# Low-rank products of samples 2 and 3 moved to the paired form, with shared bank bookkeeping for every pair

A Trainium2 kernel in raw Bass, reviewed for correctness before it was run.

## The reference

~~~python
import numpy as np
import jax
import jax.numpy as jnp
def _softmax(x, axis=-1):
    return jax.nn.softmax(x, axis=axis)
def _gelu(x):
    return jax.nn.gelu(x, approximate=True)
def _silu(x):
    return jax.nn.silu(x)
def _sigmoid(x):
    return jax.nn.sigmoid(x)
def _layernorm(x, axis=-1, eps=1e-05):
    m = jnp.mean(x, axis=axis, keepdims=True)
    v = jnp.var(x, axis=axis, keepdims=True)
    return (x - m) / jnp.sqrt(v + eps)
def _scatter_add(tgt, idx, src, axis=0):
    return tgt.at[idx].add(src)
def _segment_sum(src, seg, n):
    return jax.ops.segment_sum(src, seg, n)
kernel_name = 'mk_cond_resid_d2_seqx_r4_ebd33e'
def setup_inputs(seed: int=0):
    np.random.seed(seed)
    _w = jnp.asarray
    def _rec_inputs():
        import jax
        import jax.numpy as jnp
        _rk = jax.random.key(seed)
        x = 7.22e-05 + 1 * jax.random.normal(jax.random.fold_in(_rk, 1), (8, 512, 256), jnp.float32)
        _lenS = 512 - jax.random.randint(jax.random.fold_in(_rk, 7), (8,), 0, max(1, 512 // 4) + 1, jnp.int32)
        _lenS2 = 512 - jax.random.randint(jax.random.fold_in(_rk, 8), (8,), 0, max(1, 512 // 4) + 1, jnp.int32)
        cond_8 = jax.random.uniform(jax.random.fold_in(_rk, 11), (8, 8), jnp.float32, 0.0, 0.999837)
        return (x, cond_8)
    x, cond_8 = _rec_inputs()
    def _L0_cond_setup():
        import jax, jax.numpy as jnp
        import numpy as np
        key = jax.random.key(seed)
        k1, k2, k3, k4, k5 = jax.random.split(key, 5)
        B, N, T, O, G = (32, 64, 256, 256, 8)
        x = jax.random.normal(k1, (B, N, T), dtype=jnp.float32)
        y = jax.random.uniform(k2, (B, G), dtype=jnp.float32)
        weight = jax.random.normal(k3, (G, O, T), dtype=jnp.float32) * (1.0 / np.sqrt(T))
        mask = jax.random.uniform(k4, (O, T), dtype=jnp.float32)
        bias = jax.random.normal(k5, (O,), dtype=jnp.float32)
        return {'x': x, 'y': y, 'weight': weight, 'mask': mask, 'bias': bias}
    _L0_cond_all = _L0_cond_setup()
    _L0_cond_in = {k: v for k, v in _L0_cond_all.items() if k in ('weight', 'mask', 'bias')}
    del _L0_cond_all
    def _L1_cond_setup():
        import jax, jax.numpy as jnp
        import numpy as np
        R = 16
        ALPHA = 32.0
        SCALING = ALPHA / R
        key = jax.random.key(seed)
        ks = jax.random.split(key, 6)
        B, T, C, O, E = (16, 375, 256, 256, 8)
        x = jax.random.normal(ks[0], (B, T, C), dtype=jnp.float32)
        w = jax.random.uniform(ks[1], (B, E), dtype=jnp.float32)
        W_base = jax.random.normal(ks[2], (O, C), dtype=jnp.float32) * 0.02
        b_base = jax.random.normal(ks[3], (O,), dtype=jnp.float32) * 0.02
        As = jax.random.normal(ks[4], (E, R, C), dtype=jnp.float32) * 0.02
        Bs = jax.random.normal(ks[5], (E, O, R), dtype=jnp.float32) * 0.02
        return {'x': x, 'w': w, 'W_base': W_base, 'b_base': b_base, 'As': As, 'Bs': Bs}
    _L1_cond_all = _L1_cond_setup()
    _L1_cond_in = {k: v for k, v in _L1_cond_all.items() if k in ('W_base', 'b_base', 'As', 'Bs')}
    del _L1_cond_all
    return {'x': x, 'cond_8': cond_8, 'L0_cond_weight': _L0_cond_in['weight'], 'L0_cond_mask': _L0_cond_in['mask'], 'L0_cond_bias': _L0_cond_in['bias'], 'L1_cond_W_base': _L1_cond_in['W_base'], 'L1_cond_b_base': _L1_cond_in['b_base'], 'L1_cond_As': _L1_cond_in['As'], 'L1_cond_Bs': _L1_cond_in['Bs']}
def reference(x, cond_8, L0_cond_weight, L0_cond_mask, L0_cond_bias, L1_cond_W_base, L1_cond_b_base, L1_cond_As, L1_cond_Bs):
    import jax
    import jax.numpy as jnp
    def _L0_cond_ref(x, y, weight, mask, bias):
        import jax, jax.numpy as jnp
        import numpy as np
        masked_w = weight * mask[None, :, :]
        w_bot = jnp.einsum('bg,got->bot', y, masked_w)
        return jnp.einsum('bnt,bot->bno', x, w_bot) + bias
    def _L1_cond_ref(x, w, W_base, b_base, As, Bs):
        import jax, jax.numpy as jnp
        import numpy as np
        R = 16
        ALPHA = 32.0
        SCALING = ALPHA / R
        out = jnp.einsum('btc,oc->bto', x, W_base) + b_base
        h = jnp.einsum('btc,erc->bter', x, As)
        lora = jnp.einsum('bter,eor,be->bto', h, Bs, w)
        return out + lora * SCALING
    x = x + _L0_cond_ref(x, cond_8, L0_cond_weight, L0_cond_mask, L0_cond_bias)
    x = x + _L1_cond_ref(x, cond_8, L1_cond_W_base, L1_cond_b_base, L1_cond_As, L1_cond_Bs)
    return x
_drawn_inputs = setup_inputs
def setup_inputs(seed=0):
    import zlib
    import numpy as np
    out = dict(_drawn_inputs(seed))
    spreads = {}
    factors = {'L1_cond_b_base': 5.545}
    for name, (base, spread) in spreads.items():
        noise = np.random.default_rng([zlib.crc32(name.encode()), seed]).standard_normal(out[name].shape)
        drawn = base * np.exp(spread * noise) if base else spread * noise
        out[name] = jnp.asarray(drawn.astype(out[name].dtype))
    for name, factor in factors.items():
        out[name] = (out[name] * factor).astype(out[name].dtype)
    return out
~~~

## The kernel before

This version passed the check below.

~~~python
import concourse.bass as bass
from concourse import mybir
from contextlib import ExitStack
def conditional_residual_kernel(nc: bass.Bass, head: bass.AP, rest: bass.AP, packs: bass.AP, factors_A: bass.AP,
                                factors_B: bass.AP,
                                base: bass.AP, rows: bass.AP, xT: bass.AP, outT: bass.AP):
    f32 = mybir.dt.float32
    f32r = mybir.dt.float32r
    bf16 = mybir.dt.bfloat16
    ALU = mybir.AluOpType
    ACT = mybir.ActivationFunctionType
    P = 128
    NB, _, XW = xT.shape
    NT = 2
    TOK = XW // NT
    C = base.shape[1] // NT
    H = P
    NG = 8
    TB = P // NG
    KQ = 2
    TQ = KQ * TB
    NQ = C // TQ
    MIXW = P
    EXPW = KQ * C
    PACKW = EXPW + NT * TQ
    SCALING = 32.0 / 16
    SINGLE = 4
    XBUF = 4
    W1BUF = 4
    WARM = 28
    assert packs.shape == (NQ - 1, P, PACKW)
    OB0, OB1, OA, OBT = NB, NB + NT, NB + 2 * NT, NB + 2 * NT + C
    cut = MIXW + C
    with ExitStack() as ctx:
        def sb(name, shape, dt=f32):
            return ctx.enter_context(nc.sbuf_tensor(name, shape, dt))
        def pb(name, shape):
            return ctx.enter_context(nc.psum_tensor(name, shape, f32))
        def sem(name):
            return ctx.enter_context(nc.semaphore(name))
        packs_sb = sb("packs_sb", [P, MIXW + NQ * PACKW])
        mix = packs_sb[:, 0:MIXW]
        def pack(q):
            at = MIXW + q * PACKW
            return (packs_sb[:, at:at + EXPW].rearrange("p (k c) -> p k c", k=KQ),
                    packs_sb[:, at + EXPW:at + PACKW].rearrange("p (j t) -> p j t", j=NT))
        lora_sb = sb("lora_sb", [P, OBT + C])
        cond_er = lora_sb[:, 0:NB]
        bias0 = lora_sb[:, OB0:OB0 + NT]
        bias1 = lora_sb[:, OB1:OB1 + NT]
        A_er = lora_sb[:, OA:OA + C]
        B_er = lora_sb[:, OBT:OBT + C]
        base_sb = sb("base_sb", [P, NT, C])
        rows_sb = sb("rows_sb", [P, NT + 1, C])
        base_rows = rows_sb[:, 0:NT, :]
        bias0_row = rows_sb[:, NT, :]
        x_sb = sb("x_sb", [P, NB, NT, TOK])
        warm = sb("warm", [P, 128], bf16)
        table_sb = sb("table_sb", [P, 1])
        ident = sb("ident", [P, P])
        row_products = sb("row_products", [P, C])
        A_bias0 = sb("A_bias0", [P, 1])
        bias_sum = sb("bias_sum", [P, NT])
        base_bias0 = sb("base_bias0", [P, NT])
        low_bias = sb("low_bias", [P, NB])
        bias_sb = sb("bias_sb", [P, NT, NB])
        A_hi = sb("A_hi", [P, C], f32r)
        A_lo = sb("A_lo", [P, C], f32r)
        B_hi = sb("B_hi", [P, NB, C], f32r)
        B_lo = sb("B_lo", [P, NB, C], f32r)
        W1 = sb("W1", [P, W1BUF, NT, C])
        W1_hi = sb("W1_hi", [P, W1BUF, NT, C], f32r)
        W1_lo = sb("W1_lo", [P, W1BUF, NT, C], f32r)
        W0 = sb("W0", [P, NB, NT, C])
        W0_hi = sb("W0_hi", [P, 2, NT, C], f32r)
        W0_lo = sb("W0_lo", [P, 2, NT, C], f32r)
        M_hi = sb("M_hi", [P, 2, NT, C], f32r)
        M_lo = sb("M_lo", [P, 2, NT, C], f32r)
        def diagonal(b):
            return W0[:, b].rearrange("p j (k c) -> p (j k) c", k=NT)[:, 0:2 * NT:NT + 1, :]
        x_hi = sb("x_hi", [P, XBUF, NT, TOK], f32r)
        x_lo = sb("x_lo", [P, XBUF, NT, TOK], f32r)
        out_sb = sb("out_sb", [P, 2, NT, TOK])
        ps_out = [pb(f"ps_out{i}", [P, TOK]) for i in range(2 * NT)]
        ps_merge = [pb(f"ps_merge{i}", [P, NT, C]) for i in range(2)]
        ps_lora = [pb(f"ps_lora{i}", [P, NT, C]) for i in range(2)]
        ps_mix = ps_out
        ps_first = ps_lora + ps_merge
        ps_last = ps_lora[0][:, 0, :]
        ps_bias = ps_out[3][:, 0:NT * NB].rearrange("p (j b) -> p j b", j=NT)
        ps_row = ps_out[3][:, C:2 * C]
        mix_in, lora_arrived, base_in, rows_in = sem("mix_in"), sem("lora_arrived"), sem("base_in"), sem("rows_in")
        B_arrived = sem("B_arrived")
        pack_in = [sem(f"pack_in{q}") for q in range(NQ)]
        x_in = [sem(f"x_in{b}") for b in range(NB)]
        warm_set, ident_zero, ident_done = sem("warm_set"), sem("ident_zero"), sem("ident_done")
        base_done, dots_done, low_done, fixed_done = sem("base_done"), sem("dots_done"), sem("low_done"), sem("fixed_done")
        row_done, bias_mm, bias_done, bhi_done, blo_done = sem("row_done"), sem("bias_mm"), sem("bias_done"), sem("bhi_done"), sem("blo_done")
        ahi_done, alo_done = sem("ahi_done"), sem("alo_done")
        lora_mm, w1_done, w1hi_done, w1lo_done = sem("lora_mm"), sem("w1_done"), sem("w1hi_done"), sem("w1lo_done")
        mix_mm, w0_done, w0hi_done, w0lo_done = sem("mix_mm"), sem("w0_done"), sem("w0hi_done"), sem("w0lo_done")
        ramp_hi, ramp_first, ramp_lo = sem("ramp_hi"), sem("ramp_first"), sem("ramp_lo")
        eye_first, eye_second, eye_done = sem("eye_first"), sem("eye_second"), sem("eye_done")
        merge_mm, mhi_done, mlo_done = sem("merge_mm"), sem("mhi_done"), sem("mlo_done")
        xhi_done, xlo_done = sem("xhi_done"), sem("xlo_done")
        apply_mm = sem("apply_mm")
        out_done = [sem(f"out_done{j}") for j in range(NT)]
        last_done = sem("last_done")
        stored = [[sem(f"stored{i}{j}") for j in range(NT)] for i in range(2)]
        block = ctx.enter_context(nc.Block())
        @block.sync
        def _(sp):
            sp.dma_start(lora_sb[:, 0:OBT], factors_A).then_inc(lora_arrived, 16)
            sp.dma_start(packs_sb[:, 0:cut], head).then_inc(mix_in, 16)
            sp.dma_start(packs_sb[:, cut:MIXW + PACKW], rest).then_inc(pack_in[0], 16)
            for q in range(1, NQ):
                at = MIXW + q * PACKW
                sp.dma_start(packs_sb[:, at:at + PACKW], packs[q - 1]).then_inc(pack_in[q], 16)
            for b in range(NB):
                sp.dma_start(x_sb[:, b], xT[b].rearrange("p (j n) -> p j n", j=NT)).then_inc(x_in[b], 16)
                if b == 0:
                    sp.dma_start(rows_sb[:, :, :], rows.rearrange("p (j c) -> p j c", j=NT + 1)).then_inc(rows_in, 16)
            for b in range(NB):
                for j in range(NT):
                    if b < NB - 1 or j < NT - 1:
                        sp.wait_ge(out_done[j], b + 1)
                        sp.dma_start(outT[b, j], out_sb[:, b % 2, j, :]).then_inc(stored[b % 2][j], 16)
            sp.wait_ge(last_done, 1)
            sp.dma_start(outT[NB - 1, 1, :, 0:TOK // 2],
                         out_sb[:, 1, 1, 0:TOK // 2]).then_inc(stored[1][1], 16)
            sp.wait_ge(out_done[1], NB)
            sp.dma_start(outT[NB - 1, 1, :, TOK // 2:TOK],
                         out_sb[:, 1, 1, TOK // 2:TOK]).then_inc(stored[1][1], 16)
            for i in range(2):
                for j in range(NT):
                    sp.wait_ge(stored[i][j], 16 * (NB // 2 + (i == 1 and j == 1)))
        @block.gpsimd
        def _(pool):
            pool.memset(ident[:, :], 0.0).then_inc(ident_zero, 1)
            pool.wait_ge(ident_zero, 1)
            pool.affine_select(out=ident[:, :], in_=ident[:, :], compare_op=ALU.not_equal, fill=1.0,
                               base=0, pattern=[[-1, P]], channel_multiplier=1).then_inc(ident_done, 1)
            pool.wait_ge(ident_done, 1)
            pool.wait_ge(base_in, 16)
            for j in range(NT):
                diag = base_sb[:, j, j * P:(j + 1) * P]
                pool.tensor_tensor(diag, diag, ident[:, :], ALU.add).then_inc(base_done, 1)
            def w1_lo(b):
                pool.wait_ge(w1hi_done, b + 1)
                if b >= W1BUF:
                    pool.wait_ge(merge_mm, b - W1BUF + 1)
                pool.tensor_tensor(W1_lo[:, b % W1BUF], W1[:, b % W1BUF], W1_hi[:, b % W1BUF].bitcast(f32),
                                   ALU.subtract).then_inc(w1lo_done, 1)
            def w0_lo(b):
                pool.wait_ge(w0hi_done, b - 1)
                pool.wait_ge(merge_mm, b - 1)
                pool.tensor_tensor(W0_lo[:, b % 2], W0[:, b], W0_hi[:, b % 2].bitcast(f32),
                                   ALU.subtract).then_inc(w0lo_done, 1)
            def eye(b):
                pool.tensor_tensor(diagonal(b), diagonal(b), ident[:, :].unsqueeze(1).to_broadcast([P, NT, P]),
                                   ALU.add).then_inc(eye_done, 1)
            w1_lo(0)
            w1_lo(1)
            w1_lo(2)
            pool.wait_ge(w0_done, NQ // 2)
            pool.tensor_tensor(W0[:, 0:2, 0, 0:H], W0[:, 0:2, 0, 0:H], ident[:, :].unsqueeze(1).to_broadcast([P, 2, P]),
                               ALU.add).then_inc(eye_first, 1)
            pool.wait_ge(ramp_hi, 1)
            pool.tensor_tensor(W0_lo[:, :, :, 0:H], W0[:, 0:2, :, 0:H], W0_hi[:, :, :, 0:H].bitcast(f32),
                               ALU.subtract).then_inc(ramp_first, 1)
            w1_lo(3)
            pool.wait_ge(w0_done, NQ)
            pool.wait_ge(xlo_done, 1)
            eye(2)
            eye(3)
            w0_lo(2)
            eye(4)
            w0_lo(3)
            for b in range(4, NB):
                if b + 1 < NB:
                    eye(b + 1)
                w0_lo(b)
                w1_lo(b)
        @block.scalar
        def _(act):
            def b_hi(b):
                nc.scalar.activation(B_hi[:, b], B_er, ACT.Copy,
                                     scale=cond_er[:, b:b + 1]).then_inc(bhi_done, 1)
            def w1_hi(b):
                act.wait_ge(w1_done, b + 1 if b < SINGLE else b // 2 * 2 + 2)
                if b >= W1BUF:
                    act.wait_ge(merge_mm, b - W1BUF + 1)
                nc.scalar.activation(W1_hi[:, b % W1BUF], W1[:, b % W1BUF], ACT.Copy).then_inc(w1hi_done, 1)
            def w0_hi(b):
                act.wait_ge(eye_done, b - 1)
                act.wait_ge(merge_mm, b - 1)
                nc.scalar.activation(W0_hi[:, b % 2], W0[:, b], ACT.Copy).then_inc(w0hi_done, 1)
            def m_hi(b):
                act.wait_ge(merge_mm, b + 1)
                if b >= 2:
                    act.wait_ge(apply_mm, 2 * (b - 1))
                nc.scalar.activation(M_hi[:, b % 2], ps_merge[b % 2][:, :, :], ACT.Copy).then_inc(mhi_done, 1)
            def split_x_hi(b):
                act.wait_ge(x_in[b], 16)
                if b >= XBUF:
                    act.wait_ge(apply_mm, 2 * (b - XBUF + 1))
                nc.scalar.activation(x_hi[:, b % XBUF], x_sb[:, b], ACT.Copy).then_inc(xhi_done, 1)
            def out0(b):
                act.wait_ge(apply_mm, 2 * b + 1)
                if b == 0:
                    act.wait_ge(bias_done, 1)
                if b >= 2:
                    act.wait_ge(stored[b % 2][0], 16 * (b // 2))
                nc.scalar.activation(out_sb[:, b % 2, 0, :], ps_out[b % 2 * NT][:, :], ACT.Identity,
                                     bias=bias_sb[:, 0, b:b + 1]).then_inc(out_done[0], 1)
            act.dma_start(lora_sb[:, OBT:OBT + C], factors_B).then_inc(B_arrived, 16)
            act.wait_ge(warm_set, 1)
            nc.scalar.activation(table_sb[:, :], warm[:, 0:1], ACT.Copy)
            act.dma_start(base_sb[:, :, :], base.rearrange("p (j o) -> p j o", j=NT)).then_inc(base_in, 16)
            act.wait_ge(B_arrived, 16)
            act.wait_ge(lora_arrived, 16)
            for b in range(NB):
                b_hi(b)
            w1_hi(0)
            w1_hi(1)
            w1_hi(2)
            act.wait_ge(eye_first, 1)
            nc.scalar.activation(W0_hi[:, 0:2, :, 0:H], W0[:, 0:2, :, 0:H], ACT.Copy).then_inc(ramp_hi, 1)
            w1_hi(3)
            split_x_hi(0)
            act.wait_ge(rows_in, 16)
            act.wait_ge(w0_done, NQ)
            nc.scalar.activation(ps_row, bias0_row, ACT.Copy).then_inc(row_done, 1)
            for b in range(2):
                act.wait_ge(eye_second, 1)
                nc.scalar.activation(W0_hi[:, b, :, H:C], W0[:, b, :, H:C], ACT.Copy).then_inc(ramp_hi, 1)
            m_hi(0)
            split_x_hi(1)
            w0_hi(2)
            m_hi(1)
            for b in range(NB):
                if b + 3 < NB:
                    w0_hi(b + 3)
                if b + 2 < NB:
                    split_x_hi(b + 2)
                if 4 <= b + 3 < NB:
                    w1_hi(b + 3)
                if b + 2 < NB:
                    m_hi(b + 2)
                out0(b)
            b = NB - 1
            act.wait_ge(apply_mm, 2 * b + 2)
            act.wait_ge(stored[b % 2][1], 16 * (b // 2))
            nc.scalar.activation(out_sb[:, b % 2, 1, 0:TOK // 2], ps_out[b % 2 * NT + 1][:, 0:TOK // 2], ACT.Identity,
                                 bias=bias_sb[:, 1, b:b + 1]).then_inc(last_done, 1)
        @block.vector
        def _(dve):
            nc.vector.memset(warm[:, :], 0.0).then_inc(warm_set, 1)
            def b_lo(b):
                dve.wait_ge(bhi_done, b + 1)
                nc.vector.scalar_tensor_tensor(out=B_lo[:, b], in0=B_er, scalar=cond_er[:, b:b + 1],
                                               in1=B_hi[:, b].bitcast(f32),
                                               op0=ALU.mult, op1=ALU.subtract).then_inc(blo_done, 1)
            def w1(b):
                dve.wait_ge(lora_mm, b + 1)
                nc.vector.tensor_tensor(W1[:, b], ps_first[b][:, :, :], base_sb[:, :, :],
                                        ALU.add).then_inc(w1_done, 1)
            def w1_pair(b):
                dve.wait_ge(w1lo_done, b - W1BUF + 2)
                at = b % W1BUF
                for j in range(NT):
                    dve.wait_ge(lora_mm, b + j + 1)
                    nc.vector.tensor_tensor(W1[:, at:at + 2, j, :], ps_lora[j][:, :, :],
                                            base_sb[:, j, :].unsqueeze(1).to_broadcast([P, 2, C]),
                                            ALU.add).then_inc(w1_done, 1)
            def w0(q):
                dve.wait_ge(mix_mm, q + 1)
                dve.wait_ge(pack_in[q], 16)
                ts = slice(q * TQ, (q + 1) * TQ)
                nc.vector.tensor_tensor(
                    W0[:, :, :, ts].rearrange("p b j t -> p j b t"),
                    ps_mix[q % 4][:, :].rearrange("p (j b t) -> p j b t", j=NT, t=TQ),
                    pack(q)[1].unsqueeze(2).to_broadcast([P, NT, NB, TQ]),
                    ALU.mult).then_inc(w0_done, 1)
            def split_x_lo(b):
                dve.wait_ge(xhi_done, b + 1)
                if b >= XBUF:
                    dve.wait_ge(apply_mm, 2 * (b - XBUF + 1))
                nc.vector.tensor_tensor(x_lo[:, b % XBUF], x_sb[:, b], x_hi[:, b % XBUF].bitcast(f32),
                                        ALU.subtract).then_inc(xlo_done, 1)
            def m_lo(b):
                dve.wait_ge(mhi_done, b + 1)
                if b >= 2:
                    dve.wait_ge(apply_mm, 2 * (b - 1))
                nc.vector.tensor_tensor(M_lo[:, b % 2], ps_merge[b % 2][:, :, :], M_hi[:, b % 2].bitcast(f32),
                                        ALU.subtract).then_inc(mlo_done, 1)
            def out1(b):
                dve.wait_ge(apply_mm, 2 * b + 2)
                if b >= 2:
                    dve.wait_ge(stored[b % 2][1], 16 * (b // 2))
                nc.vector.tensor_scalar(out_sb[:, b % 2, 1, :], ps_out[b % 2 * NT + 1][:, :],
                                        bias_sb[:, 1, b:b + 1], None, ALU.add).then_inc(out_done[1], 1)
            def dot(row, out):
                return nc.vector.tensor_tensor_reduce(out=row_products[:, :], in0=row, in1=ps_row, scale=1.0,
                                                      scalar=0.0, op0=ALU.mult, op1=ALU.add, accum_out=out)
            def ramp_low(b):
                dve.wait_ge(ramp_hi, b + 2)
                nc.vector.tensor_tensor(W0_lo[:, b, :, H:C], W0[:, b, :, H:C], W0_hi[:, b, :, H:C].bitcast(f32),
                                        ALU.subtract).then_inc(ramp_lo, 1)
            dve.wait_ge(lora_arrived, 16)
            nc.vector.tensor_scalar(A_hi[:, :], A_er, SCALING, None, ALU.mult).then_inc(ahi_done, 1)
            dve.wait_ge(ahi_done, 1)
            nc.vector.scalar_tensor_tensor(out=A_lo[:, :], in0=A_er, scalar=SCALING, in1=A_hi[:, :].bitcast(f32),
                                           op0=ALU.mult, op1=ALU.subtract).then_inc(alo_done, 1)
            dve.wait_ge(B_arrived, 16)
            for b in range(4):
                b_lo(b)
            dve.wait_ge(base_done, NT)
            w1(0)
            b_lo(4)
            b_lo(5)
            w1(1)
            w0(0)
            w1(2)
            w0(1)
            w0(2)
            w0(3)
            w1(3)
            w0(4)
            w0(5)
            w0(6)
            w0(7)
            dve.wait_ge(w0_done, NQ)
            nc.vector.tensor_tensor(W0[:, 0:2, 1, H:C], W0[:, 0:2, 1, H:C], ident[:, :].unsqueeze(1).to_broadcast([P, 2, P]),
                                    ALU.add).then_inc(eye_second, 1)
            b_lo(6)
            ramp_low(0)
            ramp_low(1)
            split_x_lo(0)
            b_lo(7)
            m_lo(0)
            dve.wait_ge(row_done, 1)
            dve.wait_ge(rows_in, 16)
            dot(A_er, A_bias0[:, :]).then_inc(dots_done, 1)
            dve.wait_ge(dots_done, 1)
            nc.vector.tensor_scalar(low_bias[:, :], cond_er, A_bias0[:, :], SCALING,
                                    ALU.mult, ALU.mult).then_inc(low_done, 1)
            nc.vector.tensor_tensor(bias_sum[:, :], bias0, bias1, ALU.add).then_inc(fixed_done, 1)
            m_lo(1)
            split_x_lo(1)
            dve.wait_ge(bias_mm, 1)
            for j in range(NT):
                dve.wait_ge(dots_done, 1 + j)
                dot(base_rows[:, j, :], base_bias0[:, j:j + 1]).then_inc(dots_done, 1)
            dve.wait_ge(dots_done, 1 + NT)
            dve.wait_ge(fixed_done, 1)
            for j in range(NT):
                last = nc.vector.tensor_scalar(bias_sb[:, j, :], ps_bias[:, j, :], base_bias0[:, j:j + 1],
                                               bias_sum[:, j:j + 1], ALU.add, ALU.add)
            last.then_inc(bias_done, 1)
            dve.wait_ge(bias_done, 1)
            for b in range(1, NB):
                out1(b - 1)
                if b + 1 < NB:
                    split_x_lo(b + 1)
                    m_lo(b + 1)
                if b == 1 or b == 3:
                    w1_pair(b + 3)
            b = NB - 1
            dve.wait_ge(apply_mm, 2 * b + 3)
            dve.wait_ge(stored[b % 2][1], 16 * (b // 2))
            nc.vector.tensor_scalar(out_sb[:, b % 2, 1, TOK // 2:TOK], ps_last,
                                    bias_sb[:, 1, b:b + 1], None, ALU.add).then_inc(out_done[1], 1)
        @block.tensor
        def _(pe):
            def product(out, terms, lo_ready=None, mid_ready=None):
                for n, (hi_l, _, hi_r, _) in enumerate(terms):
                    nc.tensor.matmul(out, hi_l, hi_r, start=(n == 0), stop=False)
                if mid_ready is not None:
                    pe.wait_ge(*mid_ready)
                for hi_l, _, _, lo_r in terms:
                    nc.tensor.matmul(out, hi_l, lo_r, start=False, stop=False)
                if lo_ready is not None:
                    pe.wait_ge(*lo_ready)
                for n, (_, lo_l, hi_r, _) in enumerate(terms):
                    mm = nc.tensor.matmul(out, lo_l, hi_r, start=False, stop=(n == len(terms) - 1))
                return mm
            def lora_first():
                def term(b, j, left, right, first=False, last=False):
                    return nc.tensor.matmul(ps_lora[b][:, j, :], left[:, j * P:(j + 1) * P], right[:, b],
                                            start=first, stop=last)
                pe.wait_ge(ahi_done, 1)
                pe.wait_ge(bhi_done, 1)
                term(0, 0, A_hi, B_hi, first=True)
                pe.wait_ge(alo_done, 1)
                term(0, 0, A_lo, B_hi)
                pe.wait_ge(bhi_done, 2)
                term(1, 0, A_hi, B_hi, first=True)
                term(1, 0, A_lo, B_hi)
                pe.wait_ge(blo_done, 1)
                term(0, 0, A_hi, B_lo, last=True)
                term(0, 1, A_hi, B_hi, first=True)
                term(0, 1, A_lo, B_hi)
                term(0, 1, A_hi, B_lo, last=True).then_inc(lora_mm, 1)
                pe.wait_ge(blo_done, 2)
                term(1, 0, A_hi, B_lo, last=True)
                term(1, 1, A_hi, B_hi, first=True)
                term(1, 1, A_lo, B_hi)
                term(1, 1, A_hi, B_lo, last=True).then_inc(lora_mm, 1)
            def lora(b):
                pe.wait_ge(blo_done, b + 1)
                for j in range(NT):
                    cols = slice(j * P, (j + 1) * P)
                    mm = product(ps_first[b][:, j, :],
                                 [(A_hi[:, cols], A_lo[:, cols], B_hi[:, b], B_lo[:, b])])
                mm.then_inc(lora_mm, 1)
            def lora_pair(b, j):
                pe.wait_ge(blo_done, b + 2)
                pe.wait_ge(w1_done, b)
                both = slice(b, b + 2)
                cols = slice(j * P, (j + 1) * P)
                product(ps_lora[j][:, :, :],
                        [(A_hi[:, cols], A_lo[:, cols], B_hi[:, both], B_lo[:, both])]).then_inc(lora_mm, 1)
            def mixed(q):
                if q == 0:
                    pe.wait_ge(mix_in, 16)
                else:
                    pe.wait_ge(pack_in[q], 16)
                if q >= 4:
                    pe.wait_ge(w0_done, q - 3)
                dst = ps_mix[q % 4][:, :].rearrange("p (j b k t) -> p j b k t", j=NT, k=KQ, t=TB)
                for k in range(KQ):
                    if q == 0 and k == 1:
                        pe.wait_ge(pack_in[0], 16)
                    for j in range(NT):
                        mm = nc.tensor.matmul(dst[:, j, :, k, :], pack(q)[0][:, k, j * P:(j + 1) * P], mix,
                                              start=True, stop=True)
                mm.then_inc(mix_mm, 1)
            def merge_half(b, i, lo_ready):
                rows = slice(i * P, (i + 1) * P)
                return product(ps_merge[b % 2][:, i, :],
                               [(W0_hi[:, b % 2, j, rows], W0_lo[:, b % 2, j, rows],
                                 W1_hi[:, b % W1BUF, j], W1_lo[:, b % W1BUF, j]) for j in range(NT)], lo_ready)
            def merge(b):
                pe.wait_ge(w0hi_done, b - 1)
                pe.wait_ge(w1lo_done, b + 1)
                pe.wait_ge(mlo_done, b - 1)
                for i in range(NT):
                    mm = merge_half(b, i, (w0lo_done, b - 1))
                mm.then_inc(merge_mm, 1)
            def apply(b):
                pe.wait_ge(mhi_done, b + 1)
                pe.wait_ge(xhi_done, b + 1)
                m_lo_ready = (mlo_done, b + 1)
                for i in range(NT):
                    if b >= 2:
                        pe.wait_ge(out_done[i], b - 1)
                    if b == 1 and i == 1:
                        pe.wait_ge(bias_done, 1)
                    cols = slice(i * P, (i + 1) * P)
                    whole = b < NB - 1 or i < NT - 1
                    for n in [slice(0, TOK)] if whole else [slice(0, TOK // 2), slice(TOK // 2, TOK)]:
                        bank = ps_out[b % 2 * NT + i][:, n] if n.start == 0 else ps_last
                        product(bank, [(M_hi[:, b % 2, j, cols], M_lo[:, b % 2, j, cols],
                                        x_hi[:, b % XBUF, j, n], x_lo[:, b % XBUF, j, n]) for j in range(NT)],
                                m_lo_ready if i == 0 else None,
                                (xlo_done, b + 1) if i == 0 else None).then_inc(apply_mm, 1)
            pe.wait_ge(warm_set, 1)
            for _ in range(WARM):
                nc.tensor.matmul(ps_merge[0][:, 0, 0:P], warm[:, :], warm[:, :], start=True, stop=True)
            lora_first()
            lora(2)
            lora(3)
            for q in range(NQ):
                mixed(q)
            for b in range(2):
                pe.wait_ge(ramp_hi, 1)
                pe.wait_ge(w1lo_done, b + 1)
                pe.wait_ge(w1_done, b + 3)
                merge_half(b, 0, (ramp_first, 1))
            lora_pair(4, 0)
            for b in range(2):
                pe.wait_ge(ramp_hi, 2 + b)
                merge_half(b, 1, (ramp_lo, 1 + b)).then_inc(merge_mm, 1)
            lora_pair(4, 1)
            pe.wait_ge(w0_done, NQ)
            apply(0)
            pe.wait_ge(low_done, 1)
            for i in range(NT):
                mm = nc.tensor.matmul(ps_bias[:, i, :], B_er[:, i * P:(i + 1) * P], low_bias[:, :],
                                      start=True, stop=True)
            mm.then_inc(bias_mm, 1)
            for b in range(1, NB):
                if b + 1 < NB:
                    merge(b + 1)
                apply(b)
                if b == 2:
                    for j in range(NT):
                        lora_pair(6, j)
def kernel(x, cond_8, L0_cond_weight, L0_cond_mask, L0_cond_bias,
           L1_cond_W_base, L1_cond_b_base, L1_cond_As, L1_cond_Bs):
    import numpy as np
    import concourse.bacc as bacc
    from concourse.bass_utils import run_bass_kernel_spmd
    P = 128
    x, cond, weight, mask, bias0, base, bias1, As, Bs = (
        np.asarray(a) for a in (x, cond_8, L0_cond_weight, L0_cond_mask, L0_cond_bias,
                                L1_cond_W_base, L1_cond_b_base, L1_cond_As, L1_cond_Bs))
    NB, TOK, C = x.shape
    G = weight.shape[0]
    NT = C // P
    TB = P // G
    R = As.shape[1]
    def halves(a):
        return np.ascontiguousarray(a.reshape(NT, P, -1).transpose(1, 0, 2).reshape(P, -1))
    KQ = 2
    TQ = KQ * TB
    NQ = C // TQ
    mix = np.zeros((G, TB, NB, TB), cond.dtype)
    for t in range(TB):
        mix[:, t, :, t] = cond.T
    experts = weight.reshape(G, C, NQ, KQ, TB).transpose(0, 4, 2, 3, 1).reshape(P, NQ, KQ * C)
    masks = mask.reshape(NT, P, NQ, TQ).transpose(1, 2, 0, 3).reshape(P, NQ, NT * TQ)
    packs = np.concatenate([mix.reshape(P, P), np.concatenate([experts, masks], axis=2).reshape(P, -1)], axis=1)
    A_er = As.reshape(G * R, C)
    lora = np.concatenate([np.repeat(cond.T, R, axis=0), halves(bias0[:, None]), halves(bias1[:, None]),
                           A_er, Bs.transpose(0, 2, 1).reshape(G * R, C)], axis=1)
    rows = np.concatenate([halves(base), np.broadcast_to(bias0, (P, C))], axis=1)
    xT = np.ascontiguousarray(x.transpose(0, 2, 1).reshape(NB, NT, P, TOK).transpose(0, 2, 1, 3).reshape(NB, P, NT * TOK))
    cut = P + C
    first = P + packs.shape[1] // NQ - P // NQ
    arrays = {"head": packs[:, :cut], "rest": packs[:, cut:first],
              "packs": packs[:, first:].reshape(P, NQ - 1, -1).transpose(1, 0, 2),
              "factors_A": lora[:, :-C], "factors_B": lora[:, -C:], "base": halves(base.T), "rows": rows, "xT": xT}
    arrays = {n: np.ascontiguousarray(a) for n, a in arrays.items()}
    nc = bacc.Bacc("TRN2", target_bir_lowering=False, num_devices=1)
    f32 = mybir.dt.float32
    args = [nc.dram_tensor(f"{n}_dram", a.shape, f32, kind="ExternalInput").ap() for n, a in arrays.items()]
    outT = nc.dram_tensor("outT_dram", (NB, NT, P, TOK), f32, kind="ExternalOutput").ap()
    conditional_residual_kernel(nc, *args, outT)
    r = run_bass_kernel_spmd(nc, [{f"{n}_dram": a for n, a in arrays.items()}], core_ids=[0])
    got = np.asarray(r.results[0]["outT_dram"])
    return np.ascontiguousarray(got.reshape(NB, C, TOK).transpose(0, 2, 1))
~~~

## The change

The low-rank weight products of samples 2 and 3 are now computed as one pair, in the way samples 4/5 and 6/7 already are. Each stationary slice of `A_hi` and `A_lo` then streams 512 columns of `B_hi` and `B_lo` instead of two runs of 256. A table `ps_pair` gives each pair its PSUM banks: the merge banks for samples 2 and 3, the low-rank banks for the later pairs. The single-sample `lora` routine goes away, and the waits in `lora_pair` and `w1_pair` are adapted so that the first pair does not wait for a reuse that does not exist.

~~~diff
--- before.py
+++ after.py
@@ -23,9 +23,9 @@
     MIXW = P
     EXPW = KQ * C
     PACKW = EXPW + NT * TQ
     SCALING = 32.0 / 16
-    SINGLE = 4
+    SINGLE = 2
     XBUF = 4
     W1BUF = 4
     WARM = 28
     assert packs.shape == (NQ - 1, P, PACKW)
@@ -84,9 +84,9 @@
         ps_out = [pb(f"ps_out{i}", [P, TOK]) for i in range(2 * NT)]
         ps_merge = [pb(f"ps_merge{i}", [P, NT, C]) for i in range(2)]
         ps_lora = [pb(f"ps_lora{i}", [P, NT, C]) for i in range(2)]
         ps_mix = ps_out
-        ps_first = ps_lora + ps_merge
+        ps_pair = {2: ps_merge, 4: ps_lora, 6: ps_lora}
         ps_last = ps_lora[0][:, 0, :]
         ps_bias = ps_out[3][:, 0:NT * NB].rearrange("p (j b) -> p j b", j=NT)
         ps_row = ps_out[3][:, C:2 * C]
         mix_in, lora_arrived, base_in, rows_in = sem("mix_in"), sem("lora_arrived"), sem("base_in"), sem("rows_in")
@@ -262,16 +262,17 @@
                                                in1=B_hi[:, b].bitcast(f32),
                                                op0=ALU.mult, op1=ALU.subtract).then_inc(blo_done, 1)
             def w1(b):
                 dve.wait_ge(lora_mm, b + 1)
-                nc.vector.tensor_tensor(W1[:, b], ps_first[b][:, :, :], base_sb[:, :, :],
+                nc.vector.tensor_tensor(W1[:, b], ps_lora[b][:, :, :], base_sb[:, :, :],
                                         ALU.add).then_inc(w1_done, 1)
             def w1_pair(b):
-                dve.wait_ge(w1lo_done, b - W1BUF + 2)
+                if b >= W1BUF:
+                    dve.wait_ge(w1lo_done, b - W1BUF + 2)
                 at = b % W1BUF
                 for j in range(NT):
                     dve.wait_ge(lora_mm, b + j + 1)
-                    nc.vector.tensor_tensor(W1[:, at:at + 2, j, :], ps_lora[j][:, :, :],
+                    nc.vector.tensor_tensor(W1[:, at:at + 2, j, :], ps_pair[b][j][:, :, :],
                                             base_sb[:, j, :].unsqueeze(1).to_broadcast([P, 2, C]),
                                             ALU.add).then_inc(w1_done, 1)
             def w0(q):
                 dve.wait_ge(mix_mm, q + 1)
@@ -320,13 +321,12 @@
             b_lo(4)
             b_lo(5)
             w1(1)
             w0(0)
-            w1(2)
+            w1_pair(2)
             w0(1)
             w0(2)
             w0(3)
-            w1(3)
             w0(4)
             w0(5)
             w0(6)
             w0(7)
@@ -406,21 +406,15 @@
                 term(1, 0, A_hi, B_lo, last=True)
                 term(1, 1, A_hi, B_hi, first=True)
                 term(1, 1, A_lo, B_hi)
                 term(1, 1, A_hi, B_lo, last=True).then_inc(lora_mm, 1)
-            def lora(b):
-                pe.wait_ge(blo_done, b + 1)
-                for j in range(NT):
-                    cols = slice(j * P, (j + 1) * P)
-                    mm = product(ps_first[b][:, j, :],
-                                 [(A_hi[:, cols], A_lo[:, cols], B_hi[:, b], B_lo[:, b])])
-                mm.then_inc(lora_mm, 1)
             def lora_pair(b, j):
                 pe.wait_ge(blo_done, b + 2)
-                pe.wait_ge(w1_done, b)
+                if b >= W1BUF:
+                    pe.wait_ge(w1_done, b - 2)
                 both = slice(b, b + 2)
                 cols = slice(j * P, (j + 1) * P)
-                product(ps_lora[j][:, :, :],
+                product(ps_pair[b][j][:, :, :],
                         [(A_hi[:, cols], A_lo[:, cols], B_hi[:, both], B_lo[:, both])]).then_inc(lora_mm, 1)
             def mixed(q):
                 if q == 0:
                     pe.wait_ge(mix_in, 16)
@@ -468,10 +462,10 @@
             pe.wait_ge(warm_set, 1)
             for _ in range(WARM):
                 nc.tensor.matmul(ps_merge[0][:, 0, 0:P], warm[:, :], warm[:, :], start=True, stop=True)
             lora_first()
-            lora(2)
-            lora(3)
+            for j in range(NT):
+                lora_pair(2, j)
             for q in range(NQ):
                 mixed(q)
             for b in range(2):
                 pe.wait_ge(ramp_hi, 1)
~~~

## The check

The check is the build for the chip, then a run in the instruction-level simulator with its race detector on. The run must end, and the outputs must be finite and agree with the reference within bounds. The ways it can end:

A. it passes
B. a data race: two accesses to the same memory (SBUF, PSUM or DRAM) that nothing orders, a PSUM bank conflict among them
C. a semaphore race: a wait that different increments can meet, or an increment or clear that is not ordered with a wait and can change what the wait sees
D. deadlock or hang: instructions wait on each other for ever, whether the build finds the cycle, the simulator stops, or the run times out
E. NaN or inf turns up in an output or on the way
F. wrong values: finite, but they differ from the reference by more than the check allows
G. a read of memory that was never written or still holds another tile's data, or an access out of bounds
H. the build refuses the kernel: no space, an operand or instruction that the hardware rules do not allow, or a check of the builder such as low-precision accumulation
I. the chip stops the program with an error

## The review, before the run

Sizes: NB=8, NT=2, C=256, TOK=512, NQ=8, W1BUF=4. PSUM holds four `ps_out`, two `ps_merge` and two `ps_lora` tensors of 2 KiB per partition, so all eight banks are used.

**Counts.**
- `lora_mm` gets 2 from `lora_first`, then 3,4 from pair 2, 5,6 from pair 4 and 7,8 from pair 6. `w1_pair` waits for `b + j + 1`, which is 3,4 / 5,6 / 7,8. This matches.
- `w1_done` gets 1 and 2 from `w1(0)` and `w1(1)`, then 3,4 / 5,6 / 7,8 from the pairs. With SINGLE=2, `w1_hi(2)` and `w1_hi(3)` wait for 4, and the later ones for 6 and 8. This matches.

**Pair 2 in the merge banks.** The warm-up matmuls and the pair both run on the tensor engine, and the pair begins with start=True over the whole bank. `w1_pair(2)` reads `ps_merge[0]` (count 3) and `ps_merge[1]` (count 4). The ramp merges wait with `pe.wait_ge(w1_done, b + 3)`, which is 3 for bank 0 and 4 for bank 1. Safe.

**Layout.** `ps_pair[2][j]` holds [sample, C] for row half j. It goes to `W1[:, 2:4, j, :]`, with `base_sb[:, j, :]` broadcast over the samples. Right.

**W1 slots.** Slots 2 and 3 are first written by pair 2, so skipping the `w1lo_done` wait there is right. Pairs 4 and 6 still wait for 2 and 4.

**Progress.** Pair 2 needs `blo_done` 4, which is produced before `w1(0)`. `w0(0)` needs `mixed(0)`, which PE issues right after pair 2. `mixed(4)` needs `w0(0)`, which precedes `w1_pair(2)` on the vector engine. No cycle.

**Reuse of `ps_lora`.** This place deserves the least trust. The wait went from `pe.wait_ge(w1_done, b)` to `pe.wait_ge(w1_done, b - 2)`.
- Pair 4 overwrites what `w1(0)` and `w1(1)` read. It needs 2 and waits for 2. Safe.
- Pair 6 overwrites what `w1_pair(4)` reads. Bank 0 needs 5 and bank 1 needs 6, but it waits for 4. That count is already met by `w1_pair(2)`, and PE passed it before the ramp merges.

Something else would have to order pair 6 after `w1_pair(4)`. On the vector engine, the b=1 trip runs `out1(0)`, `split_x_lo(2)`, `m_lo(2)`, `w1_pair(4)`. On PE, pair 6 follows `merge(3)` and `apply(2)`, and their waits are:
- `mlo_done` 3, which is `m_lo(2)`, just before `w1_pair(4)`;
- `xlo_done` 3, which is `split_x_lo(2)`, earlier;
- `out_done[1]` 1, which is `out1(0)`, earlier;
- `out_done[0]` 1 and `mhi_done` 3, from the scalar engine's b=0 trip. `w1_hi(4)`, which does wait for `w1_done` 6, comes only in the b=1 trip;
- `w0lo_done` 2 and `w1lo_done` 4, which are Pool work before `w1_lo(4)`.

`blo_done` 8 is older still. The first wait that would imply the reads is `out_done[1]` 2 in `apply(3)`, issued after pair 6.

So the start=True write of `lora_pair(6, 0)` into `ps_lora[0]` is unordered with the vector read `ps_pair[b][j][:, :, :]` of `w1_pair(4)`, and the same holds for `ps_lora[1]`. The Trainium skill's "PSUM — Partial Sum Buffer" says hardware does not arbitrate a tensor write against a vector access in one bank and quadrant; the ordering must come from semaphores.

By time the read probably ends first. After `mlo_done` 3, PE still has eight 512-column matmuls, at least 1.7 us, against about 1.3 us for the two vector reads. The values would then be right in a simulated run, but a detector that goes by ordering still reports the pair.

**End of kernel.** `ps_last` shares `ps_lora[0]`. `apply(7)` waits for `out_done[1]` 6, and `out1(5)` comes after `w1_pair(6)`. Safe.

**Numerics.** The split products and their order within each element are unchanged.

Chances: A 8%, B 86%, C 2%, D 1%, E 0.5%, F 1.5%, G 0.5%, H 0.5%, I 0%.

Forecast: B

## The result

The version failed with a data race.

~~~text
PsumBankConflict: PSUM bank conflict (core 0): PE WRITE(ps_lora0) and the earlier DVE READ(ps_lora0) both use PSUM bank 6, partitions 0-31, and nothing orders them: the earlier instruction is DVE instruction #44 and engine PE is only synchronized with DVE instructions through #43. Two engines may not access one 2048-byte PSUM bank within the same 32-partition quadrant at the same time, reads included and whether or not their bytes overlap (here partitions 0-127 on DVE and 0-127 on PE): the bank is one single-ported RAM per partition and the hardware does not arbitrate. On trn2 the NEFF runs to completion and NRT reports TRAINIUM_NC_ERROR_TYPE_PSUM_COLLISION (NRT_EXEC_COMPLETED_WITH_ERR, code 1004), a colliding read can return corrupted data and a colliding Activation or DVE write is mostly dropped; measured for every pairing of a PE write, an Activation read or write and a DVE read or write in one block, clean across quadrants and across banks. Order the two with a semaphore wait, or put them on different banks. (neuron-cc's scheduler fences such pairs, in a pass concourse does not run; Tile serializes the accesses to each PSUM bank.)
Prior Instruction I-397 : DVE TensorTensor wait:S[lora_mm]>=5 out=[dt.float32@W1_set:[[2048, 128], [512, 2], [1, 256]]] in=[dt.float32@ps_lora0_set:[[512, 128], [1, 512]], dt.float32@base_sb_set:[[512, 128], [0, 2], [1, 256]]] op=AluOpType.add  update:S[w1_done]++1
Current Instruction I-693 :  PE Matmult wait:S[w1_done]>=4 out=[dt.float32@ps_lora0_set:[[512, 128], [1, 512]]] in=[dt.float32r@B_hi_set+1536:[[2048, 128], [1, 512]], dt.float32r@A_hi_set:[[256, 128], [1, 128]]] start_tensor_calc=True stop_tensor_calc=False tile_size=(128, 128) tile_position=(0, 0) 
~~~

## The repair

A later version passed the same check. Against the failing version:

~~~diff
--- before.py
+++ after.py
@@ -410,7 +410,7 @@
             def lora_pair(b, j):
                 pe.wait_ge(blo_done, b + 2)
                 if b >= W1BUF:
-                    pe.wait_ge(w1_done, b - 2)
+                    pe.wait_ge(w1_done, b)
                 both = slice(b, b + 2)
                 cols = slice(j * P, (j + 1) * P)
                 product(ps_pair[b][j][:, :, :],
~~~

## Why

The fault is the new wait in `lora_pair`: `pe.wait_ge(w1_done, b - 2)`. It should hold back a pair until the vector engine has read what the banks held before.

The two instructions in the message can be identified from their operands.
- The earlier one waits for `lora_mm` 5 and reads `ps_lora0`. In `w1_pair` the wait is `b + j + 1`, so this is `w1_pair(4)`, j=0. `w1(0)`, an earlier reader of that bank through `ps_lora[b]`, waits for 1.
- The later one reads `B_hi_set+1536`, and 1536 / 256 is sample 6. Its `A_hi` offset is 0, so j=0. It is the first matmul of `lora_pair(6, 0)`, and its wait is `S[w1_done]>=4`, which is 6 - 2.

The counts of `w1_done` are 1 and 2 from `w1(0)` and `w1(1)`, 3 and 4 from `w1_pair(2)`, 5 and 6 from `w1_pair(4)`, 7 and 8 from `w1_pair(6)`. Pair 4 reuses the banks that `w1(0)` and `w1(1)` read, so 2 is enough for it, and `b - 2` gives 2. Pair 6 reuses the banks that `w1_pair(4)` reads, because `ps_pair` maps both 4 and 6 to `ps_lora`. It needs 6. A wait for 4 is already met by `w1_pair(2)`, which reads the merge banks.

No other wait on PE supplies the missing order. Pair 6 is issued after `apply(2)`. The latest vector work that `apply(2)` waits for is `mlo_done` 3, that is `m_lo(2)`, which stands directly before `w1_pair(4)` in the vector loop's b=1 trip. This fits the message, which has PE synchronised through DVE instruction #43 while the read is #44. The waits on the scalar engine reach only its b=0 trip, and `w1_hi(4)`, which depends on the pair, is in its b=1 trip. The first wait that covers both reads is `w1lo_done` 5 in `merge(4)`, after pair 6: `w1_lo(4)` follows `w1_hi(4)`, which waits for `w1_done` 6.

The message names bank 6 and j=0 only. By the same counts `lora_pair(6, 1)` was unordered with `w1_pair(4)`, j=1, in `ps_lora[1]`. The one message printed does not show that second conflict.

The repair is one line: the wait becomes `pe.wait_ge(w1_done, b)`. For pair 6 that is 6, which `w1_pair(4)` reaches only after both of its reads, so both banks are covered before the first start=True write. For pair 4 it is 4, more than the 2 that bank reuse needs. PE has already waited for that count before `merge_half(1, 0)`, which precedes pair 4, so the stricter wait adds no order there. The wait cannot close a cycle: PE has by then already waited for `m_lo(2)`, the vector step before `w1_pair(4)`, and for `w1lo_done` 2. All that `w1_pair(4)` needs besides is `lora_mm` 5 and 6, which come from `lora_pair(4, 0)` and `lora_pair(4, 1)`, both earlier in PE order than pair 6. This is a cure: it supplies the missing order, and the repaired version passed.

The guard `if b >= W1BUF:` stayed in both places. The merge-bank mapping for pair 2, SINGLE=2 and the new vector order also stayed, so none of them caused this failure.

The evidence does not settle whether the read and the write overlapped in time in the simulated run; the message objects to the missing order. How the tool numbers DVE instructions is not shown either.

## On a chip

It can do harm if the two accesses overlap: the Trainium skill's page "PSUM — Partial Sum Buffer" says hardware does not arbitrate a TensorE write against a VectorE access in one bank and quadrant, so the run ends with status 1004 and the read can return wrong data. A write that came before the read would also replace the sums for samples 4 and 5. Whether a chip's timing would make them meet is not shown; eight 512-column matmuls between the wait for `mlo_done` 3 and the write suggest some margin, but nothing enforces it.

## The review in hindsight

The forecast was right, and the review named the exact pair that the tool reported. The deciding step was to work the shared formula out separately for each pair: "Bank 0 needs 5 and bank 1 needs 6, but it waits for 4". It then asked whether any other wait on PE implied the read, and found that the nearest was `m_lo(2)`, "just before `w1_pair(4)`", which agrees with the tool's #43 and #44.

It also kept timing apart from ordering. It estimated that the read would end first and still forecast a race, since the detector goes by ordering.

Two small faults: its list of PE waits leaves out `w0hi_done` 2 in `merge(3)` and `xhi_done` 3 in `apply(2)`. Both come from the scalar engine's work ahead of `w1_hi(4)`, namely `w0_hi(3)` and `split_x_hi(2)` in its b=0 trip, so they do not alter the conclusion. It also calls `out_done[1]` 2 in `apply(3)` the first wait that would imply the reads; `w1lo_done` 5 in `merge(4)` comes earlier and already implies them through `w1_hi(4)`, but it too is issued after pair 6. A claim that nothing orders two accesses should still list every wait.

## What to carry to other kernels

When one wait formula serves several trips, work it out for each trip against the last reader of that trip's own bank. Here `b - 2` was right for pair 4 and two counts short for pair 6, because the bank rotation is not uniform: 2 uses the merge banks, and 4 and 6 both use the low-rank banks. When a wait is loosened, list the later engine's remaining waits ahead of its access and check that one of them can be met only after the earlier access has ended; a likely margin in time is not an order.
